# Explicit completion marks for the stages of an attention head pair, awaited while the program is traced

A Trainium2 kernel in Tile, reviewed for correctness before it was run.

## The reference

~~~python
import numpy as np
import jax
import jax.numpy as jnp
def _softmax(x, axis=-1):
    return jax.nn.softmax(x, axis=axis)
def _gelu(x):
    return jax.nn.gelu(x, approximate=True)
def _silu(x):
    return jax.nn.silu(x)
def _sigmoid(x):
    return jax.nn.sigmoid(x)
def _layernorm(x, axis=-1, eps=1e-05):
    m = jnp.mean(x, axis=axis, keepdims=True)
    v = jnp.var(x, axis=axis, keepdims=True)
    return (x - m) / jnp.sqrt(v + eps)
def _scatter_add(tgt, idx, src, axis=0):
    return tgt.at[idx].add(src)
def _segment_sum(src, seg, n):
    return jax.ops.segment_sum(src, seg, n)
kernel_name = 'mk_sandwich_d1_jaxref_r4_06d1b7'
def setup_inputs(seed: int=0):
    np.random.seed(seed)
    _w = jnp.asarray
    def _L0_attn_setup():
        import jax, jax.numpy as jnp
        import numpy as np
        D_MODEL = 256
        D_STATE = 16
        D_CONV = 4
        EXPAND = 2
        D_INNER = D_MODEL * EXPAND
        B = 1
        L = 512
        key = jax.random.key(seed)
        ks = jax.random.split(key, 8)
        s = lambda k, shape, scale: jax.random.normal(k, shape, dtype=jnp.float32) * scale
        return {'x': jax.random.normal(ks[0], (B, L, D_MODEL), dtype=jnp.float32), 'in_proj_w': s(ks[1], (D_INNER * 2, D_MODEL), D_MODEL ** (-0.5)), 'conv_w': s(ks[2], (D_INNER, 1, D_CONV), D_CONV ** (-0.5)), 'conv_b': jnp.zeros((D_INNER,), jnp.float32), 'x_proj_w': s(ks[3], (2 * D_STATE + 1, D_INNER), D_INNER ** (-0.5)), 'dt_proj_w': s(ks[4], (D_INNER, 1), 1.0), 'dt_proj_b': jnp.zeros((D_INNER,), jnp.float32), 'A_log': jnp.log(jnp.broadcast_to(jnp.arange(1, D_STATE + 1, dtype=jnp.float32), (D_INNER, D_STATE))), 'D': jnp.ones((D_INNER,), jnp.float32), 'out_proj_w': s(ks[5], (D_MODEL, D_INNER), D_INNER ** (-0.5))}
    _L0_attn_in = _L0_attn_setup()
    def _L0_ffn_setup():
        import jax, jax.numpy as jnp
        import numpy as np
        D, H, P, E, K, F = (256, 16, 64, 8, 2, 1024)
        B, S = (2, 512)
        NROT = 32
        BASE = 10000.0
        EPS = 1e-05
        def _ln(x, g, b):
            m = jnp.mean(x, -1, keepdims=True)
            v = jnp.mean(jnp.square(x - m), -1, keepdims=True)
            return (x - m) * jax.lax.rsqrt(v + EPS) * g + b
        def _rope(x):
            xr, xp = (x[..., :NROT], x[..., NROT:])
            half = NROT // 2
            inv = BASE ** (-jnp.arange(half, dtype=jnp.float32) / half)
            ang = jnp.arange(x.shape[2], dtype=jnp.float32)[:, None] * inv[None, :]
            cos, sin = (jnp.cos(ang), jnp.sin(ang))
            x1, x2 = (xr[..., :half], xr[..., half:])
            xr = jnp.concatenate([x1 * cos - x2 * sin, x1 * sin + x2 * cos], -1)
            return jnp.concatenate([xr, xp], -1)
        def _gate(x, Wsel):
            s = jax.nn.sigmoid(jnp.einsum('bsd,hed->bhse', x, Wsel))
            _, idx = jax.lax.top_k(s, K)
            mask = jax.nn.one_hot(idx, E, dtype=s.dtype).sum(-2)
            return s * mask
        def _moe_attn(x, Wq, Wk, Wv, Wo, Wsel_v, Wsel_o):
            q = _rope(jnp.einsum('bsd,hdp->bhsp', x, Wq))
            k = _rope(jnp.einsum('bsd,hdp->bhsp', x, Wk))
            gv = _gate(x, Wsel_v)
            v = jnp.einsum('bsd,bhse,hedp->bhsp', x, gv, Wv)
            att = jax.nn.softmax(jnp.einsum('bhsp,bhtp->bhst', q, k) / np.sqrt(P), axis=-1)
            o = jnp.einsum('bhst,bhtp->bhsp', att, v)
            go = _gate(x, Wsel_o)
            return jnp.einsum('bhsp,bhse,hepd->bsd', o, go, Wo)
        key = jax.random.key(seed)
        ks = jax.random.split(key, 10)
        f = lambda k, sh: jax.random.normal(k, sh, jnp.float32) * 0.02
        return dict(src=jax.random.normal(ks[0], (B, S, D), jnp.float32), Wq=f(ks[1], (H, D, P)), Wk=f(ks[2], (H, D, P)), Wv=f(ks[3], (H, E, D, P)), Wo=f(ks[4], (H, E, P, D)), Wsel_v=f(ks[5], (H, E, D)), Wsel_o=f(ks[6], (H, E, D)), ln1_g=jnp.ones(D, jnp.float32), ln1_b=jnp.zeros(D, jnp.float32), ln2_g=jnp.ones(D, jnp.float32), ln2_b=jnp.zeros(D, jnp.float32), W1=f(ks[7], (D, F)), b1=jnp.zeros(F, jnp.float32), W2=f(ks[8], (F, D)), b2=jnp.zeros(D, jnp.float32))
    _L0_ffn_in = _L0_ffn_setup()
    _d = {'L0_attn_x': _L0_attn_in['x'], 'L0_attn_in_proj_w': _L0_attn_in['in_proj_w'], 'L0_attn_conv_w': _L0_attn_in['conv_w'], 'L0_attn_conv_b': _L0_attn_in['conv_b'], 'L0_attn_x_proj_w': _L0_attn_in['x_proj_w'], 'L0_attn_dt_proj_w': _L0_attn_in['dt_proj_w'], 'L0_attn_dt_proj_b': _L0_attn_in['dt_proj_b'], 'L0_attn_A_log': _L0_attn_in['A_log'], 'L0_attn_D': _L0_attn_in['D'], 'L0_attn_out_proj_w': _L0_attn_in['out_proj_w'], 'L0_ffn_Wq': _L0_ffn_in['Wq'], 'L0_ffn_Wk': _L0_ffn_in['Wk'], 'L0_ffn_Wv': _L0_ffn_in['Wv'], 'L0_ffn_Wo': _L0_ffn_in['Wo'], 'L0_ffn_Wsel_v': _L0_ffn_in['Wsel_v'], 'L0_ffn_Wsel_o': _L0_ffn_in['Wsel_o'], 'L0_ffn_ln1_g': _L0_ffn_in['ln1_g'], 'L0_ffn_ln1_b': _L0_ffn_in['ln1_b'], 'L0_ffn_ln2_g': _L0_ffn_in['ln2_g'], 'L0_ffn_ln2_b': _L0_ffn_in['ln2_b'], 'L0_ffn_W1': _L0_ffn_in['W1'], 'L0_ffn_b1': _L0_ffn_in['b1'], 'L0_ffn_W2': _L0_ffn_in['W2'], 'L0_ffn_b2': _L0_ffn_in['b2']}
    _x0 = _d['L0_attn_x']
    _d['L0_attn_x'] = jax.random.normal(jax.random.fold_in(jax.random.key(seed), 1), (8, 512, 256), dtype=_x0.dtype)
    del _x0
    return _d
def reference(L0_attn_x, L0_attn_in_proj_w, L0_attn_conv_w, L0_attn_conv_b, L0_attn_x_proj_w, L0_attn_dt_proj_w, L0_attn_dt_proj_b, L0_attn_A_log, L0_attn_D, L0_attn_out_proj_w, L0_ffn_Wq, L0_ffn_Wk, L0_ffn_Wv, L0_ffn_Wo, L0_ffn_Wsel_v, L0_ffn_Wsel_o, L0_ffn_ln1_g, L0_ffn_ln1_b, L0_ffn_ln2_g, L0_ffn_ln2_b, L0_ffn_W1, L0_ffn_b1, L0_ffn_W2, L0_ffn_b2):
    def _L0_attn_ref(x, in_proj_w, conv_w, conv_b, x_proj_w, dt_proj_w, dt_proj_b, A_log, D, out_proj_w):
        import jax, jax.numpy as jnp
        import numpy as np
        D_MODEL = 256
        D_STATE = 16
        D_CONV = 4
        EXPAND = 2
        D_INNER = D_MODEL * EXPAND
        B = 1
        L = 512
        Bb = x.shape[0]
        xz = x @ in_proj_w.T
        x_ssm, z = jnp.split(xz, 2, axis=-1)
        xt = jnp.swapaxes(x_ssm, 1, 2)
        xc = jax.lax.conv_general_dilated(xt, conv_w, window_strides=(1,), padding=[(D_CONV - 1, 0)], feature_group_count=D_INNER, dimension_numbers=('NCH', 'OIH', 'NCH'))
        xc = xc + conv_b[None, :, None]
        xc = jax.nn.silu(jnp.swapaxes(xc, 1, 2))
        A = -jnp.exp(A_log)
        xp = xc @ x_proj_w.T
        dt_r = xp[..., :1]
        Bv = xp[..., 1:1 + D_STATE]
        Cv = xp[..., 1 + D_STATE:]
        dt = jax.nn.softplus(dt_r @ dt_proj_w.T + dt_proj_b)
        dA = jnp.exp(dt[..., None] * A)
        dBx = dt[..., None] * Bv[:, :, None, :] * xc[..., None]
        def step(h, inps):
            dA_t, dBx_t, C_t = inps
            h = dA_t * h + dBx_t
            y = jnp.einsum('bdn,bn->bd', h, C_t)
            return (h, y)
        h0 = jnp.zeros((Bb, D_INNER, D_STATE), x.dtype)
        _, ys = jax.lax.scan(step, h0, (jnp.swapaxes(dA, 0, 1), jnp.swapaxes(dBx, 0, 1), jnp.swapaxes(Cv, 0, 1)))
        y = jnp.swapaxes(ys, 0, 1) + xc * D
        return y * jax.nn.silu(z) @ out_proj_w.T
    def _L0_ffn_ref(src, Wq, Wk, Wv, Wo, Wsel_v, Wsel_o, ln1_g, ln1_b, ln2_g, ln2_b, W1, b1, W2, b2):
        import jax, jax.numpy as jnp
        import numpy as np
        D, H, P, E, K, F = (256, 16, 64, 8, 2, 1024)
        B, S = (2, 512)
        NROT = 32
        BASE = 10000.0
        EPS = 1e-05
        def _ln(x, g, b):
            m = jnp.mean(x, -1, keepdims=True)
            v = jnp.mean(jnp.square(x - m), -1, keepdims=True)
            return (x - m) * jax.lax.rsqrt(v + EPS) * g + b
        def _rope(x):
            xr, xp = (x[..., :NROT], x[..., NROT:])
            half = NROT // 2
            inv = BASE ** (-jnp.arange(half, dtype=jnp.float32) / half)
            ang = jnp.arange(x.shape[2], dtype=jnp.float32)[:, None] * inv[None, :]
            cos, sin = (jnp.cos(ang), jnp.sin(ang))
            x1, x2 = (xr[..., :half], xr[..., half:])
            xr = jnp.concatenate([x1 * cos - x2 * sin, x1 * sin + x2 * cos], -1)
            return jnp.concatenate([xr, xp], -1)
        def _gate(x, Wsel):
            s = jax.nn.sigmoid(jnp.einsum('bsd,hed->bhse', x, Wsel))
            _, idx = jax.lax.top_k(s, K)
            mask = jax.nn.one_hot(idx, E, dtype=s.dtype).sum(-2)
            return s * mask
        def _moe_attn(x, Wq, Wk, Wv, Wo, Wsel_v, Wsel_o):
            q = _rope(jnp.einsum('bsd,hdp->bhsp', x, Wq))
            k = _rope(jnp.einsum('bsd,hdp->bhsp', x, Wk))
            gv = _gate(x, Wsel_v)
            v = jnp.einsum('bsd,bhse,hedp->bhsp', x, gv, Wv)
            att = jax.nn.softmax(jnp.einsum('bhsp,bhtp->bhst', q, k) / np.sqrt(P), axis=-1)
            o = jnp.einsum('bhst,bhtp->bhsp', att, v)
            go = _gate(x, Wsel_o)
            return jnp.einsum('bhsp,bhse,hepd->bsd', o, go, Wo)
        src2 = _moe_attn(src, Wq, Wk, Wv, Wo, Wsel_v, Wsel_o)
        src = src + src2
        src = _ln(src, ln1_g, ln1_b)
        src2 = jax.nn.relu(src @ W1 + b1) @ W2 + b2
        src = src + src2
        return _ln(src, ln2_g, ln2_b)
    x = L0_attn_x
    x = x + _layernorm(_L0_attn_ref(_layernorm(x, axis=-1), L0_attn_in_proj_w, L0_attn_conv_w, L0_attn_conv_b, L0_attn_x_proj_w, L0_attn_dt_proj_w, L0_attn_dt_proj_b, L0_attn_A_log, L0_attn_D, L0_attn_out_proj_w), axis=-1)
    x = x + _layernorm(_L0_ffn_ref(_layernorm(x, axis=-1), L0_ffn_Wq, L0_ffn_Wk, L0_ffn_Wv, L0_ffn_Wo, L0_ffn_Wsel_v, L0_ffn_Wsel_o, L0_ffn_ln1_g, L0_ffn_ln1_b, L0_ffn_ln2_g, L0_ffn_ln2_b, L0_ffn_W1, L0_ffn_b1, L0_ffn_W2, L0_ffn_b2), axis=-1)
    return x
_drawn_inputs = setup_inputs
def setup_inputs(seed=0):
    import zlib
    import numpy as np
    out = dict(_drawn_inputs(seed))
    spreads = {'L0_attn_conv_b': (0.0, 0.1),
     'L0_attn_dt_proj_b': (0.0, 0.1),
     'L0_attn_D': (1.0, 0.2),
     'L0_ffn_ln1_g': (1.0, 0.2),
     'L0_ffn_ln1_b': (0.0, 0.1),
     'L0_ffn_ln2_g': (1.0, 0.2),
     'L0_ffn_ln2_b': (0.0, 0.1),
     'L0_ffn_b1': (0.0, 0.487),
     'L0_ffn_b2': (0.0, 0.1)}
    factors = {'L0_ffn_Wq': 8.0,
     'L0_ffn_Wk': 8.0,
     'L0_ffn_Wv': 8.0,
     'L0_ffn_Wo': 8.0,
     'L0_ffn_Wsel_v': 8.0,
     'L0_ffn_Wsel_o': 8.0}
    for name, (base, spread) in spreads.items():
        noise = np.random.default_rng([zlib.crc32(name.encode()), seed]).standard_normal(out[name].shape)
        drawn = base * np.exp(spread * noise) if base else spread * noise
        out[name] = jnp.asarray(drawn.astype(out[name].dtype))
    for name, factor in factors.items():
        out[name] = (out[name] * factor).astype(out[name].dtype)
    return out
~~~

## The kernel before

This version read memory that it had not written, or went out of bounds:

~~~text
RuntimeError: Attempt to read data for sbuf tensor pt_0_0_853 (id: 146) accessed memory that's partially uninitialized
~~~

~~~python
import heapq
import math
from contextlib import ExitStack
import concourse.bass as bass
import concourse.tile as tile
from concourse import mybir
from concourse._compat import with_exitstack
from concourse.masks import make_identity
F32 = mybir.dt.float32
AF = mybir.ActivationFunctionType
ALU = mybir.AluOpType
AX = mybir.AxisListType
PSUM = bass.MemoryType.PSUM
P = 128
B, S, D = 8, 512, 256
ND = D // P
NT = S // P
DI, NS, KC = 512, 16, 4
NC = DI // P
NG = 2
H, HP, E, F = 16, 64, 8, 1024
NF = F // P
NROT, BASE = 32, 10000.0
EPS = 1e-5
X0 = 6.5
S0 = 0.99849881774
FAR = 1e30
LEAST = 0.5
NET, FIRST = -9, 0.2
NS_PER_COL = {"tensor_tensor_scan": 2.2, "reciprocal": 6.4, "bn_stats": 1.5}
MANUAL = {mybir.EngineType.PE, mybir.EngineType.DVE, mybir.EngineType.Activation, mybir.EngineType.Pool}
CW, CB, DTB, DD, AL = 0, 4, 5, 6, 7
NCH = AL + NS
class _Norm:
    def __init__(self, nc, vector, const, pool):
        self.nc, self.vector, self.pool = nc, vector, pool
        self.power = const.tile([P, NT], F32, name="minus_half")
        nc.gpsimd.memset(self.power, -0.5)
    def __call__(self, out, rows):
        nc, vector, n = self.nc, self.vector, len(rows)
        st = self.pool.tile([P, n, 6], F32, tag="ln_st", name="ln_st")
        mv = self.pool.tile([P, n, 2], F32, tag="ln_mv", name="ln_mv")
        rs = self.pool.tile([P, n], F32, tag="ln_rs", name="ln_rs")
        for i, r in enumerate(rows):
            vector.bn_stats(st[:, i, :], r)
            vector.bn_aggr(mv[:, i, :], st[:, i, :])
            yield 0.0
        vector.tensor_scalar(rs, mv[:, :, 1], EPS, None, ALU.add)
        nc.gpsimd.tensor_tensor(rs, rs, self.power[:, :n], ALU.pow)
        yield 1.5
        for i, r in enumerate(rows):
            vector.tensor_scalar(
                out[:, i, :], r, mv[:, i, 0:1], rs[:, i : i + 1], ALU.subtract, ALU.mult
            )
            yield 0.1
class _Order:
    def __init__(self):
        self.now, self.n, self.queue, self.rest = 0.0, 0, [], []
        self.here, self.vec = 0.0, 0.0
    def pe(self, us):
        self.now += us
        self.here = self.now
    def vector(self, us):
        self.vec = max(self.vec, self.here) + us
    def after(self, us, do):
        heapq.heappush(self.queue, (self.here + us, self.n, do))
        self.n += 1
    def then(self, us, do):
        heapq.heappush(self.queue, (max(self.here, self.vec) + us, self.n, do))
        self.n += 1
    def start(self, parts, rank, us=0.0):
        self.rest.append([self.here + us, rank, parts])
    def _part(self, r, at):
        self.here, vec = at, self.vec
        wait = next(r[2], None)
        if wait is None:
            self.rest.remove(r)
        else:
            r[0] = max(self.here, self.vec if self.vec > vec else 0.0) + wait
    def run(self, until=None):
        while until is None or not until():
            due = self.queue[0][0] if self.queue else self.now + FAR
            most = min(due, self.now)
            ready = [r for r in self.rest if r[0] <= most]
            if ready and self.vec < most - LEAST + 1e-6:
                r = min(ready, key=lambda r: r[1])
                self._part(r, max(r[0], self.vec))
            elif due <= self.now:
                self.here = due
                heapq.heappop(self.queue)[2]()
            else:
                self.here = self.now
                if until is None:
                    return
                times = [max(r[0], self.vec + LEAST) for r in self.rest] + [due]
                self.now = self.here = min(times)
class _Vector:
    def __init__(self, engine, order):
        self.engine, self.order = engine, order
    def __getattr__(self, name):
        def traced(*args, **kw):
            cols = max(math.prod(a.shape[1:]) for a in args if hasattr(a, "shape"))
            self.order.vector(0.1 + NS_PER_COL.get(name, 1.13) * 1e-3 * cols)
            return getattr(self.engine, name)(*args, **kw)
        return traced
@with_exitstack
def kernel_body(
    ctx: ExitStack,
    tc: tile.TileContext,
    x: bass.AP,
    m_in: bass.AP,
    m_chan: bass.AP,
    m_x: bass.AP,
    m_dt: bass.AP,
    m_out: bass.AP,
    wqk: bass.AP,
    wv: bass.AP,
    wo: bass.AP,
    wsel: bass.AP,
    w1: bass.AP,
    b1: bass.AP,
    w2: bass.AP,
    rows: bass.AP,
    rope: bass.AP,
    turn: bass.AP,
    out: bass.AP,
):
    nc = tc.nc
    const = ctx.enter_context(tc.tile_pool(name="const", bufs=1))
    small = ctx.enter_context(tc.tile_pool(name="small", bufs=3))
    ident = const.tile([P, P], F32, name="ident")
    make_identity(nc, ident)
    order_of = _Order()
    vector = _Vector(nc.vector, order_of)
    norm = _Norm(nc, vector, const, small)
    args = (x, m_in, m_chan, m_x, m_dt, m_out, wqk, wv, wo, wsel, w1, b1, w2, rows, rope, turn)
    _layers(tc, ident, order_of, vector, norm, *args, out)
def _layers(
    tc, ident, order_of, vector, norm, x, m_in, m_chan, m_x, m_dt, m_out, wqk, wv, wo, wsel, w1,
    b1, w2, rows, rope, turn, out,
):
    nc = tc.nc
    with ExitStack() as ctx:
        pool = lambda name, bufs, **kw: ctx.enter_context(tc.tile_pool(name=name, bufs=bufs, **kw))
        const = pool("const1", 1)
        wpool = pool("weights", 2)
        seq = pool("seq", 2)
        big = pool("big", 7)
        half = pool("half", 5)
        work = pool("work", 2)
        one = pool("one", 1)
        step = pool("step", 2)
        small = pool("small1", 4)
        psum = pool("psum", 3, space=PSUM)
        psum_a = pool("psum_a", 1, space=PSUM)
        x1_d = [tc.dram_tile([P, NT, D], F32, name=f"x1_d_{b}") for b in range(B)]
        go_d = [tc.dram_tile([H * E, S], F32, name=f"go_d_{b}") for b in range(B)]
        bc_d = [tc.dram_tile([2 * NS + 1, S], F32, name=f"bc_d_{b}") for b in range(B)]
        sz_d = [tc.dram_tile([NC // 2, P, 2, S], F32, name=f"sz_d_{b}") for b in range(B)]
        wqk_d = [tc.dram_tile([P, 2, ND, P], F32, name=f"wqk_d_{i}") for i in range(H // 2)]
        chan = const.tile([P, NC, NCH], F32, name="chan")
        w_x = const.tile([P, NC, 2 * NS + 1], F32, name="w_x")
        w_dt = const.tile([P, NC], F32, name="w_dt")
        decay = const.tile([P, NC, NS], F32, name="decay")
        w_sel = const.tile([P, ND, 2 * H * E], F32, name="w_sel")
        angle = const.tile([P, 2, 1, S], F32, name="angle")
        sign = const.tile([P, 1], F32, name="sign")
        b1_t = const.tile([P, NF], F32, name="b1_t")
        rows_t = const.tile([P, 4, D], F32, name="rows_t")
        g1, o1, g2, o2 = (rows_t[:, i : i + 1, :].to_broadcast([P, NT, D]) for i in range(4))
        order = const.tile([P, E], F32, name="order")
        for e in range(E):
            nc.gpsimd.memset(order[:, e : e + 1], float(E - e))
        def first_constants():
            nc.sync.dma_start(out=chan, in_=m_chan)
            nc.sync.dma_start(out=w_x, in_=m_x)
            nc.sync.dma_start(out=w_dt, in_=m_dt.rearrange("o (m p) -> p (o m)", p=P))
            nc.scalar.activation(decay, chan[:, :, AL : AL + NS], AF.Exp)
            nc.scalar.mul(decay, decay, -1.0)
        def later_constants():
            nc.sync.dma_start(out=w_sel, in_=wsel)
            nc.sync.dma_start(out=angle[:, :, 0, :], in_=rope)
            half_turn = half.tile([P, P], F32, tag="half", name="half_turn")
            nc.sync.dma_start(out=half_turn, in_=turn)
            nc.sync.dma_start(out=b1_t, in_=b1)
            nc.sync.dma_start(
                out=rows_t.rearrange("p r d -> p (r d)"),
                in_=rows[:, : 4 * D].to_broadcast([P, 4 * D]),
            )
            yield 8.0
            vector.tensor_reduce(sign, half_turn, AX.X, ALU.add)
            vector.tensor_scalar(angle[:, 1, 0, :], angle[:, 1, 0, :], sign, None, ALU.mult)
            for i in range(H // 2):
                w = wpool.tile([P, 2, ND, P], F32, tag="wqk", name=f"wqk_s_{i}")
                nc.sync.dma_start(out=w, in_=wqk[i])
                yield 6.0
                nc.scalar.mul(w[:, 0], w[:, 0], HP**-0.5)
                nc.sync.dma_start(out=wqk_d[i], in_=w)
        def banks(name):
            return psum.tile([P, 2, S], F32, tag="mm", name=name)
        def to_features(to, frm, name):
            ps = banks(f"ps_tr_{name}")
            for c in range(ND):
                for t in range(NT):
                    nc.tensor.transpose(ps[:, c, bass.ts(t, P)], frm[:, t, bass.ts(c, P)], ident)
            nc.scalar.copy(to, ps)
        das = [const.tile([P, NG, S], F32, name=f"da_{i}") for i in range(2)]
        for da in das:
            nc.gpsimd.memset(da[:, :, 0:1], 0.0)
        n = NT * 2 * H
        state = {}
        pe, after, then = order_of.pe, order_of.after, order_of.then
        def front(b):
            while b > 1 and not (b - 2 in gated and (b < 3 or b - 3 in finished)):
                yield 1.0
            xin = big.tile([P, NT, D], F32, tag="big", name=f"xin_{b}")
            nc.sync.dma_start(out=xin, in_=x[b].rearrange("(t p) d -> p t d", p=P))
            xn = big.tile([P, NT, D], F32, tag="big", name=f"xn_m_{b}")
            yield 5.0
            yield from norm(xn, [xin[:, t, :] for t in range(NT)])
            xt = one.tile([P, ND, S], F32, tag="xt_m", name=f"xt_m_{b}")
            to_features(xt, xn, f"m_{b}")
            pe(1.05)
            yield 1.2
            def project(m):
                w = wpool.tile([P, ND, 2 * P], F32, tag="w_m", name=f"w_in_{b}_{m}")
                nc.sync.dma_start(out=w, in_=m_in[:, :, m * P : (m + 2) * P])
                ps = banks(f"ps_in_{b}_{m}")
                for i in range(2):
                    for c in range(ND):
                        nc.tensor.matmul(
                            ps[:, i, :], lhsT=w[:, c, bass.ts(i, P)], rhs=xt[:, c, :],
                            start=(c == 0), stop=(c == ND - 1),
                        )
                pe(3.42)
                return ps
            def gate():
                for m in range(0, NC, 2):
                    ps = project(NC + m)
                    sz = big.tile([P, 2, S], F32, tag="big", name=f"sz_{b}_{m}")
                    nc.scalar.activation(sz, ps, AF.Silu)
                    nc.sync.dma_start(out=sz_d[b][m // 2], in_=sz)
                    yield 1.5
            raw = []
            for m in range(0, NC, 2):
                ps = project(m)
                raw.append(big.tile([P, 2, S], F32, tag="big", name=f"raw_{b}_{m}"))
                nc.scalar.copy(raw[-1], ps)
                yield 1.2
            while b == 1 and 0 not in through:
                yield 1.0
            xs = []
            for m in range(NC):
                if m % 2 == 0:
                    xs.append(big.tile([P, 2, S], F32, tag="big", name=f"xs_{b}_{m}"))
                src, to = raw[m // 2][:, m % 2, :], xs[-1][:, m % 2, :]
                tap = lambda k: chan[:, m, CW + k : CW + k + 1]
                vector.tensor_scalar(
                    to, src, tap(KC - 1), chan[:, m, CB : CB + 1], ALU.mult, ALU.add
                )
                for k in range(KC - 1):
                    yield 0.0
                    late = KC - 1 - k
                    vector.scalar_tensor_tensor(
                        to[:, late:], src[:, : S - late], tap(k), to[:, late:], ALU.mult, ALU.add
                    )
                yield 0.0
            yield 0.1
            for xc in xs:
                nc.scalar.activation(xc, xc, AF.Silu)
            yield 3.6
            px = banks(f"ps_x_{b}")
            for m in range(NC):
                nc.tensor.matmul(
                    px[: 2 * NS + 1, 0, :], lhsT=w_x[:, m, :], rhs=xs[m // 2][:, m % 2, :],
                    start=(m == 0), stop=(m == NC - 1),
                )
            pe(3.42)
            bcd = half.tile([2 * NS + 1, S], F32, tag="half", name=f"bcd_{b}")
            nc.scalar.copy(bcd, px[: 2 * NS + 1, 0, :])
            nc.sync.dma_start(out=bc_d[b], in_=bcd)
            row = half.tile([P, S], F32, tag="half", name=f"row_{b}")
            nc.sync.dma_start(
                out=row, in_=bc_d[b][2 * NS : 2 * NS + 1, :].to_broadcast([P, S])
            )
            yield 1.0
            if b:
                yield from gate()
            yield 2.0
            us, lns = [], []
            for m in range(0, NC, 2):
                u = big.tile([P, 2, S], F32, tag="big", name=f"u_{b}_{m}")
                for i in range(2):
                    nc.scalar.activation(u[:, i, :], row, AF.Abs, **step_size(m + i))
                yield 1.4
                nc.scalar.activation(u, u, AF.Exp, scale=-1.0)
                us.append(u)
                yield 1.1
            for u in us:
                m = 2 * len(lns)
                ln = big.tile([P, 2, S], F32, tag="big", name=f"ln_{b}_{m}")
                lns.append(ln)
                nc.scalar.activation(ln, u, AF.Ln, bias=1.0)
                yield 2.4
                for i in range(2):
                    w = half.tile([P, S], F32, tag="half", name=f"w_{b}_{m + i}")
                    vector.tensor_scalar(w, u[:, i, :], 1.0, 1.0, ALU.add, ALU.subtract)
                    yield 0.0
                    vector.tensor_tensor(u[:, i, :], u[:, i, :], w, ALU.subtract)
                    yield 0.0
                vector.tensor_tensor(ln, ln, u, ALU.add)
                yield 0.0
            prepared[b] = xs, lns, row
            if b == 0:
                yield 9.0
                yield from gate()
        def step_size(m):
            return dict(scale=w_dt[:, m : m + 1], bias=chan[:, m, DTB : DTB + 1])
        def mamba(b):
            while b not in prepared or (b and b - 1 not in scanned):
                yield 0.5
            xs, lns, row = prepared[b]
            dt = one.tile([P, NC, S], F32, tag="dt", name=f"dt_{b}")
            dtx = one.tile([P, NC, S], F32, tag="dtx", name=f"dtx_{b}")
            for m in range(NC):
                nc.scalar.activation(dt[:, m, :], row, AF.Relu, **step_size(m))
                if m % 2:
                    yield 1.0
            for m in range(0, NC, 2):
                two = slice(m, m + 2)
                vector.tensor_tensor(dt[:, two], dt[:, two], lns[m // 2], ALU.add)
                yield 0.0
                vector.tensor_tensor(dtx[:, two], dt[:, two], xs[m // 2], ALU.mult)
                yield 0.1
            while b and b - 1 not in through:
                yield 0.5
            xc = one.tile([P, NC, S], F32, tag="xc", name=f"xc_{b}")
            for m in range(NC):
                nc.scalar.mul(xc[:, m, :], xs[m // 2][:, m % 2, :], chan[:, m, DD : DD + 1])
            def decays(k):
                g, m = k // NC * NG, k % NC
                for j in range(NG):
                    nc.scalar.activation(
                        das[k % 2][:, j, 1:S], dt[:, m, 1:S], AF.Exp,
                        scale=decay[:, m, g + j : g + j + 1],
                    )
            def add(k, h, j):
                nc.gpsimd.dma_start(out=xc[:, k % NC, :], in_=h[:, j, :], accum_op=ALU.add)
            scanning.add(b)
            if b + 1 < B:
                order_of.start(front(b + 1), 2 * b - 1 if b else FIRST)
                order_of.start(mamba(b + 1), 2 * (b + 1))
            steps = NS // NG * NC
            decays(0)
            hs = {}
            for k in range(steps):
                g, m = k // NC * NG, k % NC
                if m == 0:
                    bt = step.tile([P, NG, S], F32, tag="bt", name=f"bt_{b}_{g}")
                    ct = step.tile([P, NG, S], F32, tag="ct", name=f"ct_{b}_{g}")
                    for to, r in ((bt, g), (ct, NS + g)):
                        nc.sync.dma_start(
                            out=to.rearrange("p n s -> p (n s)"),
                            in_=bc_d[b][r : r + NG, :].rearrange("n s -> (n s)").unsqueeze(0)
                            .to_broadcast([P, NG * S]),
                        )
                h = hs[k] = step.tile([P, NG, S], F32, tag="h", bufs=4, name=f"h_{b}_{k}")
                vector.tensor_tensor(
                    h, bt, dtx[:, m : m + 1, :].to_broadcast([P, NG, S]), ALU.mult
                )
                if k + 1 < steps:
                    decays(k + 1)
                yield 0.0
                flat = h.rearrange("p n s -> p (n s)")
                vector.tensor_tensor_scan(
                    flat, das[k % 2].rearrange("p n s -> p (n s)"), flat, 0.0, ALU.mult, ALU.add
                )
                if k:
                    add(k - 1, hs[k - 1], 0)
                if k > 1:
                    add(k - 2, hs.pop(k - 2), 1)
                yield 0.0
                vector.tensor_tensor(h, h, ct, ALU.mult)
                yield 0.0
            add(steps - 1, hs[steps - 1], 0)
            add(steps - 2, hs[steps - 2], 1)
            scanned.add(b)
            while 0 < b < B - 1 and b + 1 not in prepared:
                yield 0.5
            sz = []
            for m in range(0, NC, 2):
                sz.append(big.tile([P, 2, S], F32, tag="big", name=f"sz_1_{b}_{m}"))
                nc.sync.dma_start(out=sz[-1], in_=sz_d[b][m // 2])
            xin = big.tile([P, NT, D], F32, tag="big", name=f"xin_1_{b}")
            nc.sync.dma_start(out=xin, in_=x[b].rearrange("(t p) d -> p t d", p=P))
            yield 5.2
            add(steps - 1, hs[steps - 1], 1)
            yield 3.5
            for m in range(0, NC, 2):
                vector.tensor_tensor(xc[:, m : m + 2], xc[:, m : m + 2], sz[m // 2], ALU.mult)
                yield 0.0
            yield 0.1
            w = []
            for m in range(0, NC, 2):
                w.append(wpool.tile([P, 2, D], F32, tag="w_m", name=f"w_out_{b}_{m}"))
                nc.sync.dma_start(out=w[-1], in_=m_out[:, m : m + 2, :])
            po = banks(f"ps_out_{b}").rearrange("p a (t d) -> p (a t) d", d=D)
            for t in range(NT):
                for m in range(NC):
                    nc.tensor.matmul(
                        po[:, t, :], lhsT=xc[:, m, bass.ts(t, P)], rhs=w[m // 2][:, m % 2, :],
                        start=(m == 0), stop=(m == NC - 1),
                    )
                pe(1.71)
                if t == 1:
                    yield 0.0
            through.add(b)
            x1 = big.tile([P, NT, D], F32, tag="big", name=f"x1_{b}")
            nc.scalar.copy(x1, po)
            yield 1.2
            yield from norm(x1, [x1[:, t, :] for t in range(NT)])
            vector.tensor_tensor(x1, x1, xin, ALU.add)
            nc.sync.dma_start(out=x1_d[b], in_=x1)
            yield 0.0
            while b > 1 and b - 2 not in summed:
                yield 1.0
            xn = big.tile([P, NT, D], F32, tag="big", name=f"xn_{b}")
            yield from norm(xn, [x1[:, t, :] for t in range(NT)])
            xt = seq.tile([P, ND, S], F32, tag="xt", name=f"xt_{b}")
            to_features(xt, xn, f"g_{b}")
            pe(1.05)
            yield 1.2
            key = big.tile([P, n, E], F32, tag="big", name=f"key_{b}")
            s = big.tile([P, n, E], F32, tag="big", name=f"s_{b}")
            ps = banks(f"ps_sel_{b}")
            for t in range(NT):
                for c in range(ND):
                    nc.tensor.matmul(
                        ps[:, t // 2, bass.ts(t % 2, 2 * H * E)], lhsT=xt[:, c, bass.ts(t, P)],
                        rhs=w_sel[:, c, :], start=(c == 0), stop=(c == ND - 1),
                    )
            pe(3.42)
            yield 0.1
            flat = ps.rearrange("p a (n e) -> p (a n) e", e=E)
            vector.tensor_scalar(key, flat, X0, None, ALU.min)
            nc.scalar.activation(s, flat, AF.Exp, scale=-1.0)
            yield 2.5
            vector.tensor_scalar(s, s, 1.0, None, ALU.add)
            yield 0.0
            gv = seq.tile([P, NT, H, E], F32, tag="gv", name=f"gv_{b}")
            gt = half.tile([P, NT, H, E], F32, tag="half", name=f"gt_{b}")
            which = "p (t g h) e -> p t g h e"
            def best(g, to):
                mine = lambda tile: tile.rearrange(which, t=NT, g=2)[:, :, g]
                sg, kg = mine(s), mine(key)
                for t in range(NT):
                    vector.reciprocal(sg[:, t], sg[:, t])
                    yield 0.0
                a = half.tile([P, NT, H, E], F32, tag="half", name=f"a_{b}_{g}")
                vector.tensor_scalar(a, sg, S0, 0.0, ALU.subtract, ALU.max)
                yield 0.0
                vector.scalar_tensor_tensor(kg, a, 16.0, kg, ALU.mult, ALU.add)
                yield 0.0
                for k in range(2):
                    hit = half.tile([P, NT, H, E], F32, tag="half", name=f"hit_{b}_{g}_{k}")
                    top = small.tile([P, NT, H], F32, tag="top", bufs=1, name=f"top_{b}_{g}_{k}")
                    wide = top.unsqueeze(3).to_broadcast([P, NT, H, E])
                    vector.tensor_reduce(top, kg, AX.X, ALU.max)
                    yield 0.0
                    vector.tensor_tensor(hit, kg, wide, ALU.is_equal)
                    yield 0.0
                    vector.tensor_tensor(
                        hit, hit, order.unsqueeze(1).unsqueeze(1).to_broadcast([P, NT, H, E]),
                        ALU.mult,
                    )
                    yield 0.0
                    vector.tensor_reduce(top, hit, AX.X, ALU.max)
                    yield 0.0
                    vector.tensor_tensor(hit, hit, wide, ALU.is_equal)
                    yield 0.0
                    if k == 0:
                        vector.scalar_tensor_tensor(kg, hit, -FAR, kg, ALU.mult, ALU.add)
                        yield 0.0
                        vector.tensor_tensor(to, sg, hit, ALU.mult)
                    else:
                        vector.tensor_tensor(hit, sg, hit, ALU.mult)
                        yield 0.0
                        vector.tensor_tensor(to, to, hit, ALU.add)
                    yield 0.0
            yield from best(0, gv)
            state[b] = xt, gv
            order_of.start(heads(b, best, gt), 2 * b + 0.5)
        def heads(b, best, gt):
            yield from best(1, gt)
            yield 0.1
            ps = banks(f"ps_go_{b}")
            for t in range(NT):
                nc.tensor.transpose(
                    ps[:, 0, bass.ts(t, P)], gt[:, t].rearrange("p h e -> p (h e)"), ident
                )
            pe(0.6)
            go = half.tile([P, S], F32, tag="half", name=f"go_{b}")
            nc.scalar.copy(go, ps[:, 0, :])
            nc.sync.dma_start(out=go_d[b], in_=go)
            gated.add(b)
        class Pair:
            def __init__(self, b, pair):
                self.b, self.pair, self.id = b, pair, f"{b}_{pair}"
                self.xt, self.gv = state[b]
                self.p, self.og = {}, {}
            def project(self):
                w = wpool.tile([P, 2, ND, P], F32, tag="wqk", name=f"wqk_{self.id}")
                nc.sync.dma_start(out=w, in_=wqk_d[self.pair])
                ps = banks(f"ps_qk_{self.id}")
                for i in range(2):
                    for c in range(ND):
                        nc.tensor.matmul(
                            ps[:, i, :], lhsT=w[:, i, c, :], rhs=self.xt[:, c, :],
                            start=(c == 0), stop=(c == ND - 1),
                        )
                pe(3.42)
                after(0.05, lambda: self.turned(ps))
            def turned(self, ps):
                self.sin = work.tile([P, 2, S], F32, tag="p", name=f"sin_{self.id}")
                vector.tensor_tensor(
                    self.sin, ps, angle[:, 1].to_broadcast([P, 2, S]), ALU.mult
                )
                self.qk = one.tile([P, 2, S], F32, tag="qk", name=f"qk_{self.id}")
                vector.tensor_tensor(
                    self.qk, ps, angle[:, 0].to_broadcast([P, 2, S]), ALU.mult
                )
                then(0.0, self.rotate)
            def rotate(self):
                for j in range(0, P, HP):
                    for to, frm in ((j, j + NROT // 2), (j + NROT // 2, j)):
                        nc.gpsimd.dma_start(
                            out=self.qk[to : to + NROT // 2].rearrange("p i s -> p (i s)"),
                            in_=self.sin[frm : frm + NROT // 2].rearrange("p i s -> p (i s)"),
                            accum_op=ALU.add,
                        )
            def scores(self, t):
                if t == 0:
                    self.pt = one.tile([P, 2, NT, S], F32, tag="pt", name=f"pt_{self.id}")
                ps = banks(f"ps_s_{self.id}_{t}")
                for j in range(2):
                    feats = slice(j * HP, j * HP + HP)
                    nc.tensor.matmul(
                        ps[:, j, :], lhsT=self.qk[feats, 0, bass.ts(t, P)], rhs=self.qk[feats, 1, :],
                        start=True, stop=True,
                    )
                pe(1.13)
                low = small.tile([P, 2], F32, tag="low", name=f"low_{self.id}_{t}")
                p = self.p[t] = work.tile([P, 2, S], F32, tag="p", name=f"p_{self.id}_{t}")
                total = small.tile([P, 2], F32, tag="total", name=f"total_{self.id}_{t}")
                def lowest():
                    vector.tensor_reduce(low, ps, AX.X, ALU.max, negate=True)
                    then(0.0, exponentials)
                def exponentials():
                    for j in range(2):
                        nc.scalar.activation(
                            p[:, j, :], ps[:, j, :], AF.Exp, bias=low[:, j : j + 1],
                            accum_out=total[:, j : j + 1],
                        )
                    after(2.0, scaled)
                def scaled():
                    vector.reciprocal(total, total)
                    for j in range(2):
                        nc.scalar.mul(p[:, j, :], p[:, j, :], total[:, j : j + 1])
                after(0.05, lowest)
            def turn_over(self, t):
                pp = banks(f"ps_pt_{self.id}_{t}")
                for j in range(2):
                    for i in range(NT):
                        nc.tensor.transpose(
                            pp[:, j, bass.ts(i, P)], self.p[t][:, j, bass.ts(i, P)], ident
                        )
                pe(1.05)
                after(
                    0.05,
                    lambda: nc.scalar.copy(
                        self.pt[:, :, :, bass.ts(t, P)], pp.rearrange("p j (i q) -> p j i q", q=P)
                    ),
                )
            def values(self, k):
                if k == 0:
                    self.v = one.tile([P, 2, NT, HP], F32, tag="v", name=f"v_{self.id}")
                j, t = k // 2, k % 2 * 2
                if t == 0:
                    self.wv = wpool.tile([P, ND, E * HP], F32, tag="wv", name=f"wv_{self.id}_{j}")
                    nc.sync.dma_start(out=self.wv, in_=wv[2 * self.pair + j])
                ps = banks(f"ps_v_{self.id}_{k}")
                for i in range(2):
                    for c in range(ND):
                        nc.tensor.matmul(
                            ps[:, i, :], lhsT=self.xt[:, c, bass.ts(t + i, P)],
                            rhs=self.wv[:, c, :], start=(c == 0), stop=(c == ND - 1),
                        )
                pe(3.42)
                after(0.05, lambda: self.weighted(k, ps))
            def weighted(self, k, ps):
                j, t = k // 2, k % 2 * 2
                ve = work.tile([P, 2, E, HP], F32, tag="ve", name=f"ve_{self.id}_{k}")
                gate = self.gv[:, t : t + 2, 2 * self.pair + j, :]
                vector.tensor_tensor(
                    ve, ps.rearrange("p a (e i) -> p a e i", i=HP),
                    gate.unsqueeze(3).to_broadcast([P, 2, E, HP]), ALU.mult,
                )
                nc.gpsimd.tensor_tensor(ve[:, :, 0:4], ve[:, :, 0:4], ve[:, :, 4:8], ALU.add)
                nc.gpsimd.tensor_tensor(ve[:, :, 0:2], ve[:, :, 0:2], ve[:, :, 2:4], ALU.add)
                nc.gpsimd.tensor_tensor(
                    self.v[:, j, t : t + 2, :], ve[:, :, 0], ve[:, :, 1], ALU.add
                )
            def attend(self):
                po = banks(f"ps_o_{self.id}")
                for t in range(NT):
                    for j in range(2):
                        nc.tensor.matmul(
                            po[j * HP : j * HP + HP, 0, :], lhsT=self.v[:, j, t, :],
                            rhs=self.pt[:, j, t, :], start=(t == 0), stop=(t == NT - 1),
                        )
                pe(4.4)
                self.o = one.tile([P, 1, S], F32, tag="o", name=f"o_{self.id}")
                nc.scalar.copy(self.o, po[:, 0:1, :])
                after(0.8, lambda: self.weigh(0))
                after(0.9, lambda: self.weigh(1))
            def weigh(self, q):
                gb = wpool.tile([P, 2, S], F32, tag="gb", name=f"gb_{self.id}_{q}")
                for j in range(2):
                    r = (2 * self.pair + j) * E + 2 * q
                    nc.sync.dma_start(
                        out=gb[j * HP : j * HP + HP].rearrange("p e s -> p (e s)"),
                        in_=go_d[self.b][r : r + 2, :].rearrange("e s -> (e s)")
                        .unsqueeze(0).to_broadcast([HP, 2 * S]),
                    )
                og = self.og[q] = work.tile([P, 2, S], F32, tag="og", name=f"og_{self.id}_{q}")
                vector.tensor_tensor(og, self.o.to_broadcast([P, 2, S]), gb, ALU.mult)
            def add_output(self, k):
                if self.pair == 0 and k == 0:
                    sums[self.b] = psum_a.tile([P, ND, S], F32, tag="sum", name=f"ps_a_{self.b}")
                pa, q, i = sums[self.b], k // 2, k % 2
                if i == 0:
                    w = self.wo = wpool.tile(
                        [P, 2, D], F32, tag="wo", name=f"wo_{self.id}_{q}"
                    )
                    for j in range(2):
                        nc.sync.dma_start(
                            out=w[j * HP : j * HP + HP],
                            in_=wo[2 * self.pair + j][:, q, :].rearrange("(i p) d -> p i d", i=2),
                        )
                for c in range(ND):
                    nc.tensor.matmul(
                        pa[:, c, :], lhsT=self.wo[:, i, bass.ts(c, P)], rhs=self.og[q][:, i, :],
                        start=(self.pair == 0 and k == 0),
                        stop=(self.pair == H // 2 - 1 and k == E - 1),
                    )
                pe(1.71)
                if i == 1 and q + 2 < E // 2:
                    after(0.05, lambda: self.weigh(q + 2))
        def feed_forward(b, pa):
            xt, _ = state.pop(b)
            acc = big.tile([P, ND, S], F32, tag="big", name=f"acc_{b}")
            vector.tensor_tensor(acc, xt, pa, ALU.add)
            summed.add(b)
            yield 0.1
            while b + 1 < B and not (b + 1 in gated and (b + 2 == B or b + 2 in scanning)):
                yield 1.0
            ps = banks(f"ps_acc_{b}")
            ps = ps.rearrange("p a (t d) -> p (a t) d", d=D)
            for t in range(NT):
                for c in range(ND):
                    nc.tensor.transpose(ps[:, t, bass.ts(c, P)], acc[:, c, bass.ts(t, P)], ident)
            pe(1.05)
            y = big.tile([P, NT, D], F32, tag="big", name=f"y_{b}")
            nc.scalar.copy(y, ps)
            yield 1.2
            yield from norm(y, [y[:, t, :] for t in range(NT)])
            vector.tensor_tensor(y, y, g1, ALU.mult)
            yield 0.0
            vector.tensor_tensor(y, y, o1, ALU.add)
            yield 0.1
            yt = big.tile([P, ND, S], F32, tag="big", name=f"yt_{b}")
            to_features(yt, y, f"f_{b}")
            pe(1.05)
            yield 1.2
            b2 = half.tile([P, 1, D], F32, tag="half", name=f"b2_{b}")
            nc.sync.dma_start(out=b2[:, 0, :], in_=rows[:, 4 * D :].to_broadcast([P, D]))
            vector.tensor_tensor(y, y, b2.to_broadcast([P, NT, D]), ALU.add)
            for k in range(2):
                w = big.tile([P, ND, F // 2], F32, tag="big", name=f"w1_{b}_{k}")
                nc.sync.dma_start(out=w, in_=w1[:, :, k * F // 2 : (k + 1) * F // 2])
                hid = []
                for f in range(0, NF // 2, 2):
                    ps = banks(f"ps_f1_{b}_{k}_{f}")
                    h = big.tile([P, 2, S], F32, tag="big", name=f"hid_{b}_{k}_{f}")
                    for i in range(2):
                        at = k * NF // 2 + f + i
                        for c in range(ND):
                            nc.tensor.matmul(
                                ps[:, i, :], lhsT=w[:, c, bass.ts(f + i, P)], rhs=yt[:, c, :],
                                start=(c == 0), stop=(c == ND - 1),
                            )
                        pe(1.71)
                        nc.scalar.activation(
                            h[:, i, :], ps[:, i, :], AF.Relu, bias=b1_t[:, at : at + 1]
                        )
                    hid.append(h)
                    yield 6.0
                w = big.tile([P, NF // 2, D], F32, tag="big", name=f"w2_{b}_{k}")
                nc.sync.dma_start(out=w, in_=w2[:, k * NF // 2 : (k + 1) * NF // 2, :])
                ps = banks(f"ps_f2_{b}_{k}").rearrange("p a (t d) -> p (a t) d", d=D)
                for t in range(NT):
                    for f in range(NF // 2):
                        nc.tensor.matmul(
                            ps[:, t, :], lhsT=hid[f // 2][:, f % 2, bass.ts(t, P)], rhs=w[:, f, :],
                            start=(f == 0), stop=(f == NF // 2 - 1),
                        )
                    pe(1.71)
                    if t == 1:
                        yield 0.0
                yield 0.1
                vector.tensor_tensor(y, y, ps, ALU.add)
                yield 4.0
            z = big.tile([P, NT, D], F32, tag="big", name=f"z_{b}")
            x1 = big.tile([P, NT, D], F32, tag="big", name=f"x1_f_{b}")
            nc.sync.dma_start(out=x1, in_=x1_d[b])
            yield from norm(z, [y[:, t, :] for t in range(NT)])
            vector.tensor_tensor(z, z, g2, ALU.mult)
            yield 0.0
            vector.tensor_tensor(z, z, o2, ALU.add)
            yield 0.0
            yield from norm(z, [z[:, t, :] for t in range(NT)])
            vector.tensor_tensor(z, z, x1, ALU.add)
            nc.sync.dma_start(out=out[b].rearrange("(t p) d -> p t d", p=P), in_=z)
            finished.add(b)
        sums, prepared = {}, {}
        scanning, scanned, through, gated, summed, finished = (set() for _ in range(6))
        def follow(b, pair):
            b, pair = (b, pair + 1) if pair + 1 < H // 2 else (b + 1, 0)
            if b < B:
                order_of.run(lambda: b in state)
                pairs[b, pair] = Pair(b, pair)
                pairs[b, pair].project()
        def ahead(n, following):
            for part in (
                "v0", "s0", 0, 1, "v1", "s1", 2, 3, "t0", "s2", "v2", "t1", "s3", 4, 5, "v3", "t2",
                following, 6, "t3", 7,
            ):
                if isinstance(part, int):
                    if last:
                        last.add_output(part)
                elif isinstance(part, str):
                    {"v": n.values, "s": n.scores, "t": n.turn_over}[part[0]](int(part[1]))
                else:
                    part()
                order_of.run()
        last = None
        with tc.manual_schedule(engines=MANUAL):
            first = front(0)
            order_of.start(first, 0, next(first))
            order_of.start(mamba(0), 0)
            first_constants()
            order_of.run(lambda: 0 in scanning)
            order_of.start(later_constants(), NET)
            order_of.run(lambda: 0 in state)
            pairs = {}
            follow(-1, H // 2 - 1)
            for b in range(B):
                for pair in range(H // 2):
                    now = pairs.pop((b, pair))
                    ahead(now, lambda: follow(b, pair))
                    if pair == 0 and b:
                        order_of.start(feed_forward(b - 1, sums[b - 1]), NET)
                    order_of.run(lambda: b in gated)
                    now.attend()
                    order_of.run()
                    last = now
            order_of.run(lambda: 1 in last.og)
            for k in range(E):
                last.add_output(k)
                order_of.run()
            order_of.start(feed_forward(B - 1, sums[B - 1]), NET)
            order_of.run(lambda: not (order_of.queue or order_of.rest))
def _constants(np):
    half = NROT // 2
    inv = np.float32(BASE) ** (-np.arange(half, dtype=np.float32) / np.float32(half))
    ang = inv[:, None] * np.arange(S, dtype=np.float32)[None, :]
    cos, sin = np.ones((HP, S), np.float32), np.zeros((HP, S), np.float32)
    cos[:NROT] = np.tile(np.cos(ang), (2, 1))
    sin[:NROT] = np.tile(np.sin(ang), (2, 1))
    rope = np.stack([np.tile(cos, (2, 1)), np.tile(sin, (2, 1))], 1)
    turn = np.zeros((P, P), np.float32)
    for h in range(2):
        for i in range(half):
            a, b = h * HP + i, h * HP + half + i
            turn[b, a] = -1.0
            turn[a, b] = 1.0
    return rope, turn
def _laid_out(np, v):
    v = {k: np.asarray(a) for k, a in v.items()}
    m = {k[len("L0_attn_"):]: a for k, a in v.items() if k.startswith("L0_attn_")}
    f = {k[len("L0_ffn_"):]: a for k, a in v.items() if k.startswith("L0_ffn_")}
    def blocks(a):
        return np.moveaxis(a.reshape(-1, P, *a.shape[1:]), 0, 1)
    chan = np.concatenate(
        [m["conv_w"][:, 0, :]] + [m[k][:, None] for k in ("conv_b", "dt_proj_b", "D")] + [m["A_log"]], 1
    )
    x_rows = np.concatenate([m["x_proj_w"][1:], m["x_proj_w"][:1]], 0)
    qk = np.stack([f["Wq"], f["Wk"]], 0).reshape(2, H // 2, 2, ND, P, HP)
    qk = qk.transpose(1, 4, 0, 3, 2, 5).reshape(H // 2, P, 2, ND, P)
    wv = f["Wv"].reshape(H, E, ND, P, HP).transpose(0, 3, 2, 1, 4).reshape(H, P, ND, E * HP)
    wo = f["Wo"].reshape(H, E // 2, P, D).transpose(0, 2, 1, 3)
    sel = np.stack([f["Wsel_v"], f["Wsel_o"]], 0).reshape(2 * H * E, D)
    rope, turn = _constants(np)
    return {
        "x": m["x"],
        "m_in": blocks(m["in_proj_w"].T),
        "m_chan": blocks(chan),
        "m_x": blocks(x_rows.T),
        "m_dt": m["dt_proj_w"].reshape(1, DI),
        "m_out": blocks(m["out_proj_w"].T),
        "wqk": qk,
        "wv": wv,
        "wo": wo,
        "wsel": blocks(sel.T),
        "w1": blocks(f["W1"]),
        "b1": blocks(f["b1"]),
        "w2": blocks(f["W2"]),
        "rows": np.concatenate([f[k] for k in ("ln1_g", "ln1_b", "ln2_g", "ln2_b", "b2")])[None],
        "rope": rope,
        "turn": turn,
    }
def kernel(**inputs):
    import numpy as np
    import concourse.bacc as bacc
    from concourse.bass_utils import run_bass_kernel_spmd
    nc = bacc.Bacc("TRN2", target_bir_lowering=False, num_devices=1)
    arrays, args = {}, []
    for name, a in _laid_out(np, inputs).items():
        a = np.ascontiguousarray(a)
        arrays[f"in_{name}_dram"] = a
        dt = mybir.dt.from_np(a.dtype)
        args.append(nc.dram_tensor(f"in_{name}_dram", a.shape, dt, kind="ExternalInput").ap())
    args.append(nc.dram_tensor("out_dram", (B, S, D), F32, kind="ExternalOutput").ap())
    with tile.TileContext(nc) as tc:
        kernel_body(tc, *args)
    r = run_bass_kernel_spmd(nc, [arrays], core_ids=[0])
    return r.results[0]["out_dram"]
~~~

## The change

The kernel traces instructions in the order that a small time model chooses, and several stages of a head pair are queued as callbacks for a later model time. The change gives each `Pair` a set `done`. Each stage that reads a tile first runs the model until the callbacks that write that tile have been traced. This covers the rotated q/k, the scaled probabilities, their transposed copies and the gated values, and `add_output` waits for its own `og[q]`, so for these tiles the trace order of writer and reader no longer rests on the estimated times.

~~~diff
--- before.py
+++ after.py
@@ -507,8 +507,11 @@
             def __init__(self, b, pair):
                 self.b, self.pair, self.id = b, pair, f"{b}_{pair}"
                 self.xt, self.gv = state[b]
                 self.p, self.og = {}, {}
+                self.done = set()
+            def need(self, *what):
+                order_of.run(lambda: self.done.issuperset(what))
             def project(self):
                 w = wpool.tile([P, 2, ND, P], F32, tag="wqk", name=f"wqk_{self.id}")
                 nc.sync.dma_start(out=w, in_=wqk_d[self.pair])
                 ps = banks(f"ps_qk_{self.id}")
@@ -537,9 +540,11 @@
                             out=self.qk[to : to + NROT // 2].rearrange("p i s -> p (i s)"),
                             in_=self.sin[frm : frm + NROT // 2].rearrange("p i s -> p (i s)"),
                             accum_op=ALU.add,
                         )
+                self.done.add("qk")
             def scores(self, t):
+                self.need("qk")
                 if t == 0:
                     self.pt = one.tile([P, 2, NT, S], F32, tag="pt", name=f"pt_{self.id}")
                 ps = banks(f"ps_s_{self.id}_{t}")
                 for j in range(2):
@@ -565,23 +570,25 @@
                 def scaled():
                     vector.reciprocal(total, total)
                     for j in range(2):
                         nc.scalar.mul(p[:, j, :], p[:, j, :], total[:, j : j + 1])
+                    self.done.add(("p", t))
                 after(0.05, lowest)
             def turn_over(self, t):
+                self.need(("p", t))
                 pp = banks(f"ps_pt_{self.id}_{t}")
                 for j in range(2):
                     for i in range(NT):
                         nc.tensor.transpose(
                             pp[:, j, bass.ts(i, P)], self.p[t][:, j, bass.ts(i, P)], ident
                         )
                 pe(1.05)
-                after(
-                    0.05,
-                    lambda: nc.scalar.copy(
+                def copied():
+                    nc.scalar.copy(
                         self.pt[:, :, :, bass.ts(t, P)], pp.rearrange("p j (i q) -> p j i q", q=P)
-                    ),
-                )
+                    )
+                    self.done.add(("pt", t))
+                after(0.05, copied)
             def values(self, k):
                 if k == 0:
                     self.v = one.tile([P, 2, NT, HP], F32, tag="v", name=f"v_{self.id}")
                 j, t = k // 2, k % 2 * 2
@@ -609,9 +616,11 @@
                 nc.gpsimd.tensor_tensor(ve[:, :, 0:2], ve[:, :, 0:2], ve[:, :, 2:4], ALU.add)
                 nc.gpsimd.tensor_tensor(
                     self.v[:, j, t : t + 2, :], ve[:, :, 0], ve[:, :, 1], ALU.add
                 )
+                self.done.add(("v", k))
             def attend(self):
+                self.need(*((of, t) for of in ("pt", "v") for t in range(NT)))
                 po = banks(f"ps_o_{self.id}")
                 for t in range(NT):
                     for j in range(2):
                         nc.tensor.matmul(
@@ -637,8 +646,9 @@
             def add_output(self, k):
                 if self.pair == 0 and k == 0:
                     sums[self.b] = psum_a.tile([P, ND, S], F32, tag="sum", name=f"ps_a_{self.b}")
                 pa, q, i = sums[self.b], k // 2, k % 2
+                order_of.run(lambda: q in self.og)
                 if i == 0:
                     w = self.wo = wpool.tile(
                         [P, 2, D], F32, tag="wo", name=f"wo_{self.id}_{q}"
                     )
@@ -773,9 +783,8 @@
                     order_of.run(lambda: b in gated)
                     now.attend()
                     order_of.run()
                     last = now
-            order_of.run(lambda: 1 in last.og)
             for k in range(E):
                 last.add_output(k)
                 order_of.run()
             order_of.start(feed_forward(B - 1, sums[B - 1]), NET)
~~~

## The check

The check is the build for the chip, then a run in the instruction-level simulator with its race detector on. The run must end, and the outputs must be finite and agree with the reference within bounds. The ways it can end:

A. it passes
B. a data race: two accesses to the same memory (SBUF, PSUM or DRAM) that nothing orders, a PSUM bank conflict among them
C. a semaphore race: a wait that different increments can meet, or an increment or clear that is not ordered with a wait and can change what the wait sees
D. deadlock or hang: instructions wait on each other for ever, whether the build finds the cycle, the simulator stops, or the run times out
E. NaN or inf turns up in an output or on the way
F. wrong values: finite, but they differ from the reference by more than the check allows
G. a read of memory that was never written or still holds another tile's data, or an access out of bounds
H. the build refuses the kernel: no space, an operand or instruction that the hardware rules do not allow, or a check of the builder such as low-precision accumulation
I. the chip stops the program with an error

## The review, before the run

**The reported read.** PE, DVE, Activation and Pool run in trace order, and a reader traced before its writer has no dependency on it. For pair (0,0) `last` is `None`, so parts 6 and 7 add no PE time. `turn_over(3)` queued its copy 0.05 after `now`, and the following `order_of.run()` stops at `now`. If batch 0 was already gated, `attend` was traced before the fourth quarter of `pt` was written. That matches the partial initialisation of `pt_0_0`. `attend` now runs until all four `("pt", t)` and four `("v", k)` are present.

**Can a wait never end?** `run(until)` keeps advancing if nothing is left to satisfy it, so each key needs a producer that is already queued.
- `"qk"`: `project` queues `turned`, which queues `rotate`.
- `("p", t)`: `scores(t)` queues `lowest`, `exponentials`, `scaled`. Every `t` part follows its `s` part.
- `("pt", t)`: `turn_over(t)` queues `copied`.
- `("v", k)`: k = 0..3, and `range(NT)` is 0..3.
- `og[0]` and `og[1]` come from `attend`. `og[2]` and `og[3]` come from `add_output(1)` and `add_output(3)`, both before k = 4 and 6.

All waits are called from the main sequence, so `run` is never nested inside a callback. Every stage calls `pe()` after its wait, which resets `here`.

**Slots in trace order.**
- `work` "p", two slots, order sin, p0..p3, next sin: p2 follows `t0`, p3 follows `t1`, the next sin follows `t2`, and the next p0 follows `t3`. Safe.
- `qk`, one slot: `following` comes after `s3`. Safe.
- `pt` and `v`, one slot: the first writes of the next pair follow the previous `attend`. Safe.
- `o`, one slot: `add_output(6)` forces `weigh(3)` before the next `attend`. This is now firm.
- `og`, two slots: `weigh(2)` follows `add_output(1)`, and the next pair's `weigh` follows `add_output(7)`. Safe.
- PSUM: 3×2 banks for `mm` plus 2 for `sum`, eight in all. Tiles left half written across a yield are at most `ps_out` and `ps_f2`. Others are released by DVE or Activation work that does not wait on later PE work.

**Least trusted place.** The extra `run` calls can trace background parts earlier, and `big` has seven slots. While `front(b+1)` is prepared it holds two `xs` and two `ln`. `mamba(b)` then takes two `sz` and one `xin`, exactly seven. For b = 0, two `xs`, two `u`, one `ln`, plus `key` and `s`, is also seven, because `u_0` is released before the second `ln` is written. The limits come from `prepared`, `gated`, `finished`, `summed` and `through`, not from model times, so a moved part should not exceed them. `xt` and `gv` are guarded by `b - 2 not in summed`. The `sum` bank is read by the first step of `feed_forward`, which has top rank and about nine microseconds of PE work before the next `add_output(0)`.

**PSUM flags.** In `attend` the two open groups share a bank but lie in partitions 0–63 and 64–127. The Trainium skill's PSUM page states that clearing is per bank and 32-partition quadrant, so neither clears the other. `ps_out`, `ps_sel` and `ps_f2` finish each group before the next starts in that bank.

**DRAM and DMA.** `go_d` is written before `gated`, and the main loop waits on `gated` before `attend`. `wqk_d` is filled at top rank during the first scan. The four rotate accumulates go to disjoint rows. Accumulates into `xc` are ordered as writes to one tile.

**Numerics.** The sine sign gives −x2·sin and +x1·sin. Softmax subtracts the maximum, and softplus stays finite. The top-2 tie rule prefers the lower index. None of this changed, but `feed_forward` and the attention of the later batches were not reached by the failed run, so some risk remains.

Chances: A 0.74, B 0.04, C 0.01, D 0.08, E 0.01, F 0.05, G 0.05, H 0.01, I 0.01.

Forecast: A.

## The result

The version passed the check. It also gave the right result on a Trainium2 chip.

## Why

**The earlier failure.** The message named `pt_0_0`, which is batch 0, pair 0 by `name=f"pt_{self.id}"`. Only `attend` reads that tile, and only the copies queued by `turn_over` write it.

Counting the tail of `ahead` for that pair shows how a copy could be late. `turn_over(3)` ends with `pe(1.05)`, which sets `here` to `now`, and queues the copy 0.05 later. A bare `order_of.run()` serves only work that is due by `now`. Part 7 adds no PE time, because `last` is `None` for this pair alone. `order_of.run(lambda: b in gated)` returns at once if batch 0 is already gated. In that case `attend` is traced with the fourth quarter of `pt` unwritten. For every later pair, `add_output(7)` adds 1.71 and makes the copy due.

**Why `attend` now holds.** `copied` adds `("pt", t)` after `nc.scalar.copy`, and `weighted` adds `("v", k)` after its last Pool addition. `attend` begins with `self.need(*((of, t) for of in ("pt", "v") for t in range(NT)))`. The wait has no time limit, so the writer precedes the reader in trace order and Tile can order the two engines.

**Why the waits end.** Each producer is queued before its wait: `rotate` by way of `project`, `scaled` by way of `scores(t)`, and `copied` by way of `turn_over(t)`. `NT` is 4 and k runs 0 to 3, so the eight keys match. A small slip would be `self.need("p", t)` without the inner tuple. It would wait for the keys `"p"` and `t`, which nothing adds, and `run` would step the model clock for ever (not run).

**Where the mark stands matters.** `self.done.add(("p", t))` is in `scaled`, after the multiplication by the reciprocal. Placed in `exponentials`, it could let `turn_over` transpose unnormalised probabilities, which would give finite wrong values (not run).

**The removed line.** `order_of.run(lambda: 1 in last.og)` is covered by `order_of.run(lambda: q in self.og)` in `add_output`. `weigh(0)` and `weigh(1)` are queued by `attend`, and `weigh(2)` and `weigh(3)` by `add_output(1)` and `add_output(3)`. Waiting for `og[2]` or `og[3]` before those calls would never end.

**Single slots.** `o` has one slot. `add_output(6)` waits for `og[3]`, so `weigh(3)`, the last reader of the old `o`, is traced before the next `attend` writes a new one. `qk` has one slot, and `following` stands after `"s3"`. The two `p` slots follow the order sin, p0 to p3, next sin. `scores(0)` needs `"qk"`, so `rotate` has read the old sin before p1 takes its slot.

**The seven `big` slots.** In batches 1 to 6, `front(b + 1)` leaves two `xs` and two `ln`, and `mamba(b)` adds two `sz` and one `xin`. That makes exactly seven. `b - 3 in finished` keeps the tiles of `feed_forward` out of this period. Dropping that guard could add an eighth live tile and a build deadlock (not run).

**What stays open.** The message does not say which quarter of `pt` was missing, nor whether batch 0 was gated by then. No run tries the waits one at a time, so only the wait for `pt` is tied to a failure; the others may be precautions.

## On a chip

The values of a simulator run by themselves leave open whether the real timing of accumulating DMAs, such as `add` into `xc`, loses an addition; two of them that nothing orders are a data race, which the race detector looks for. The Trainium skill's page "DMA: Bandwidth & Descriptors" says that nothing holds the bytes between an accumulate's read and its write, so the earlier DMA's semaphore must be awaited. Here the chip run gave the right result, which covers that run and not every timing.

## The review in hindsight

The forecast was right. The deciding step was "`attend` now runs until all four `("pt", t)` and four `("v", k)` are present", together with the check that each awaited key "needs a producer that is already queued". The first closes the reported read and the second closes the hang that a new wait can bring.

The review also found why only the first pair was exposed: `last` is `None`, so the final part adds no PE time. It kept the condition "If batch 0 was already gated", which the message does not settle.

Its least trusted place, the seven `big` slots, was the right one to count, since extra `run` calls move background parts. The claim that the limits do not come from model times holds up for b = 0 too: after `through`, `front(1)` holds at most five tiles and the tail of `mamba(0)` at most two. It does not hold for the last batch: `while 0 < b < B - 1` skips b = 7, so only model times keep the two `sz` and one `xin` of `mamba(7)` apart from the up to five tiles of `feed_forward(5)`. Nothing failed there.

## What to carry to other kernels

Where trace order on an engine decides what a reader sees, a reader should wait for a mark that its writer sets, not for an estimated time. In such a change, check that each mark is set after the last write, that its key is spelled the same on both sides, and that its producer is already queued when the wait begins. Then count the live tiles of each tag again, since a wait can move other work earlier. Look first at the first trip, where a missing predecessor removes time that every other trip has.
